# A change to a kernel

A Trainium2 kernel in raw Bass. Each change is traced through the code before it is run; then its result is given, and at the end why.

## The inputs

The reference program's inputs, by name, type and shape:

~~~text
x: float32 [16, 64, 256]
ctx_2048: float32 [16, 64, 256]
pos_BxS2: int32 [16, 64]
itok_BxS_4096_4607: int32 [16, 64]
mask_1xSxS2_ff0: float32 [1, 64, 64]
g_xattn: float32 [4]
g_ffn: float32 [4]
L0_xattn_Wi: float32 [768, 16]
L0_xattn_bi: float32 [16]
L0_xattn_Wf: float32 [768, 16]
L0_xattn_bf: float32 [16]
L0_xattn_ln_scale: float32 [256]
L0_ffn_w_gate: float32 [1024, 256]
L0_ffn_w_up: float32 [1024, 256]
L0_ffn_w_down: float32 [256, 1024]
L1_xattn_Wq: float32 [64, 64]
L1_xattn_bq: float32 [64]
L1_xattn_Wk: float32 [64, 64]
L1_xattn_bk: float32 [64]
L1_xattn_Wv: float32 [64, 64]
L1_xattn_bv: float32 [64]
L1_xattn_Wo: float32 [64, 64]
L1_xattn_bo: float32 [64]
L1_ffn_router_w: float32 [256, 8]
L1_ffn_gate_w: float32 [8, 256, 512]
L1_ffn_up_w: float32 [8, 256, 512]
L1_ffn_down_w: float32 [8, 512, 256]
L2_xattn_Wq: float32 [256, 2048]
L2_xattn_bq: float32 [2048]
L2_xattn_Wk: float32 [256, 512]
L2_xattn_bk: float32 [512]
L2_xattn_Wv: float32 [256, 512]
L2_xattn_bv: float32 [512]
L2_xattn_Wo: float32 [2048, 256]
L2_xattn_qn_w: float32 [128]
L2_xattn_kn_w: float32 [128]
L2_ffn_gate_w: float32 [16, 256]
L2_ffn_expert_up_w: float32 [16, 352, 256]
L2_ffn_expert_down_w: float32 [16, 256, 176]
L2_ffn_shared_up_w: float32 [704, 256]
L2_ffn_shared_down_w: float32 [256, 352]
L3_xattn_Wq: float32 [2048, 256]
L3_xattn_Wk: float32 [512, 256]
L3_xattn_Wv: float32 [512, 256]
L3_xattn_Wo: float32 [256, 2048]
L3_xattn_q_norm_w: float32 [128]
L3_xattn_k_norm_w: float32 [128]
L3_ffn_w_gate_up: float32 [2048, 256]
L3_ffn_w_proj: float32 [256, 1024]
~~~

## The kernel

This version passes the check below. Parts that the changes do not touch are left out, as marked.

~~~python
from contextlib import ExitStack
import numpy as np
import concourse.bass as bass
from concourse import mybir
F32 = mybir.dt.float32
BF16 = mybir.dt.bfloat16
I32 = mybir.dt.int32
ALU = mybir.AluOpType
ACT = mybir.ActivationFunctionType
AX = mybir.AxisListType
P = 128
B, S, D = 16, 64, 256
N = B * S
NT = N // P
KC = D // P
# ... lines 16 to 29 left out
        self.nc, self.at, self.end = nc, start, end
    def __call__(self, name, shape, dt):
        size = int(np.prod(shape[1:])) * (2 if dt == BF16 else 4)
        self.at = (self.at + 63) // 64 * 64
# ... lines 34 to 42 left out
def program(nc, a, stages=8):
    ctx = ExitStack()
    with ctx:
# ... lines 46 to 56 left out
        identf = sb("ident_f32", [P, P])
        identb = sb("ident_bf16", [P, P], BF16)
        onesf = sb("ones_f32", [P, P])
# ... lines 60 to 69 left out
        ps = ctx.enter_context(nc.psum_tensor("psum", [P, 8, 512], F32))
# ... lines 71 to 105 left out
        def ln_dve(e):
# ... lines 107 to 114 left out
            for i in range(NT):
                e.tensor_scalar(yt[:, i, :], xt[:, i, :], mv[:, i, 0:1], rstd[:, i:i + 1],
                                ALU.subtract, ALU.mult).then_inc(y_ready, 1)
        def turn_pe(e, turn, src, ln=0):
# ... lines 119 to 125 left out
        def turn_act(e, turn, hi, full=None):
            for b in range(4):
# ... lines 128 to 131 left out
                e.activation(hi[:, cc, th * HALF:(th + 1) * HALF], ps[:, b, :], ACT.Copy).then_inc(yTh_ready, 1)
# ... lines 133 to 142 left out
        def setup_sync(e):
            e.dma_start(identf[:, :], a["ident"]).then_inc(loaded, 16)
            e.dma_start(gates[:, 0:4], a["g_xattn"].unsqueeze(0).broadcast_to([P, 4])).then_inc(loaded, 16)
            e.dma_start(gates[:, 4:8], a["g_ffn"].unsqueeze(0).broadcast_to([P, 4])).then_inc(loaded, 16)
# ... lines 147 to 161 left out
        def setup_dve(e):
            e.wait_ge(loaded, LOADED)
            e.tensor_copy(identb[:, :], identf[:, :]).then_inc(ident_ready, 1)
# ... lines 165 to 211 left out
        def l0_sync(e):
            e.dma_start(wg[:, :, :], a["l0_gates"].rearrange("(k p) n -> p k n", p=P)).then_inc(l0_in, 16)
            for r in range(2):
                e.dma_start(l0bi[16 * r:16 * r + 16, 0:1], a["l0_bi"].unsqueeze(1)).then_inc(l0_in, 16)
                e.dma_start(l0bi[32 + 16 * r:48 + 16 * r, 1:2], a["l0_bf"].unsqueeze(1)).then_inc(l0_in, 16)
            e.dma_start(l0rows[0:32, :, :], a["l0_rows"].unsqueeze(0).broadcast_to([32, 2, N])).then_inc(l0_in, 16)
# ... lines 218 to 220 left out
            e.dma_start(lnsc[:, :], a["l0_ln_scale"].unsqueeze(0).broadcast_to([P, D])).then_inc(l0_in, 16)
        L0_IN = 16 * 10
        def l0_pe(e):
# ... lines 224 to 226 left out
            for half in range(2):
                s = slice(half * HALF, (half + 1) * HALF)
                n = 0
                for kc in range(6):
                    src = (yTh, yTl) if kc < KC else (cTh, cTl)
# ... lines 232 to 274 left out
        def l0_act(e):
# ... lines 276 to 279 left out
            e.activation(T_[0:32, :], T_[0:32, :], ACT.Ln, bias=1.0).then_inc(l0_l, 1)
            e.wait_ge(l0_m, 1)
            e.activation(T_[:, 0:256], ps[:, 4, 0:256], ACT.Exp, scale=-1.0).then_inc(l0_e, 1)
            for i in range(NT):
# ... lines 284 to 286 left out
                e.activation(Pm[:, :, :], ps[:, 0:2, :], ACT.Exp).then_inc(l0_p, 1)
# ... lines 288 to 298 left out
        def l0_dve(e):
            e.wait_ge(l0_in, L0_IN)
            dve_step(e, e.tensor_copy(wgh[:, :, :], wg[:, :, :]))
            e.tensor_tensor(wgl[:, :, :], wg[:, :, :], wgh[:, :, :], ALU.subtract).then_inc(l0_w, 1)
# ... lines 303 to 353 left out
            full = [P, NT, NH0, DH0]
# ... lines 355 to 427 left out
        def f0_pe(e):
            e.wait_ge(f0_su, 1)
            e.matmul(ps[:, 7, 0:3], onesf[:, :], f0c[:, 0:3], start=True, stop=True).then_inc(f0_tot, 1)
# ... lines 431 to 474 left out
        def f0_act(e):
            for cc in range(KC):
                e.wait_ge(f0_xp, cc + 1)
                e.activation(f0xT[:, cc, :], psb[:, cc, :], ACT.Copy).then_inc(f0_xT, 1)
# ... lines 479 to 483 left out
            for i in range(NT):
# ... lines 485 to 487 left out
                e.activation(f0zT[:, i % 2, :, :], psb[:, 4 + i % 2, :].rearrange("p (j t) -> p j t", j=FJ), ACT.Copy).then_inc(f0_zt, 1)
# ... lines 489 to 564 left out
        def f0_pool(e):
            for n, (src, dst, h) in enumerate(((f0A, f0Z, 4), (f0Z, f0A, 2), (f0A, f0Z, 1))):
# ... lines 567 to 569 left out
                e.tensor_tensor(w[:, :, 1, :], v[:, :, 0, :], v[:, :, 1, :], ALU.subtract).then_inc(f0_bf, 1)
# ... lines 571 to 638 left out
        def c1_sync(e):
# ... lines 640 to 642 left out
            e.dma_start(c1bv[:, :], a["c1_bv"].unsqueeze(0).broadcast_to([P, P])).then_inc(c1_in, 16)
# ... lines 644 to 651 left out
        def c1_pe(e):
            e.wait_ge(c1_in, C1_IN)
            e.wait_ge(c1_z, 1)
            def project(what, i):
# ... lines 656 to 659 left out
                else:
                    w, src = (0, yt) if what == "q" else (2, ct)
# ... lines 662 to 687 left out
            def scores(u, j):
# ... lines 689 to 756 left out
        def c1_act(e):
            def hi(n):
# ... lines 759 to 761 left out
                e.activation(c1Ph[:, n % 4, :, :], c1P[:, n % 4, :, :], ACT.Copy).then_inc(c1_ph, 1)
            def stacks(u):
# ... lines 764 to 766 left out
                e.activation(c1QK[:, u % 3, :, :], ps[:, 6, :].rearrange("p (r t) -> p r t", r=2), ACT.Copy).then_inc(c1_qk, 1)
            def exponentials(n):
# ... lines 769 to 771 left out
                e.activation(c1P[:, n % 4, :, :], ps[:, 2 + n % 3, :].rearrange("p (k t) -> p k t", k=2), ACT.Exp,
                             scale=float(1.0 / np.sqrt(np.float32(DH1)))).then_inc(c1_p, 1)
            for n in range(C1_SLOTS):
                for what, i in c1_jobs(n):
                    if what == "ot":
                        e.wait_ge(c1_full, c1_events["ot", i])
                        e.activation(c1T[:, :], ps[:, 7, 0:T1], ACT.Copy).then_inc(c1_read, 1)
# ... lines 779 to 789 left out
        def c1_dve(e):
# ... lines 791 to 847 left out
            for n in range(C1_SLOTS):
# ... lines 849 to 854 left out
                if n < H1:
                    e.wait_ge(c1_sm, n + 1)
                    e.tensor_reduce(c1M[:, u % 2, j, :], ps[:, n % 2, :].rearrange("p (q t) -> p q t", q=2), AX.X, ALU.max).then_inc(c1_mx, 1)
# ... lines 858 to 869 left out
        def c1_pool(e):
            for n in range(4 * U1):
# ... lines 872 to 874 left out
                e.tensor_tensor(c1Pl[:, n % 4, :, :], c1P[:, n % 4, :, :], c1Ph[:, n % 4, :, :], ALU.subtract).then_inc(c1_pl, 1)
# ... lines 876 to 885 left out
        def moe(tag, k, ln, turn, experts, chunks, group, route, use, loads_before):
# ... lines 887 to 938 left out
            def split_hi(e, q, s, it):
# ... lines 940 to 942 left out
                e.activation(wh[:, s, :], wr[:, s, :], ACT.Copy).then_inc(s_wh, 1)
            def split_lo(e, q, s, it):
# ... lines 945 to 947 left out
                e.tensor_tensor(wl[:, s, :], wr[:, s, :], wh[:, s, :], ALU.subtract).then_inc(s_wl, 1)
# ... lines 949 to 1005 left out
            def act(e):
# ... lines 1007 to 1009 left out
                e.activation(rt[:, 1, :], rt[:, 0, :], ACT.Exp, scale=(-1.0 if route is route_one else 1.0)).then_inc(s_ex, 1)
                for q in range(2):
                    split_hi(e, q, q, 0)
                def body(it):
                    for n_ in range(steps):
# ... lines 1015 to 1027 left out
                        e.activation(hh[:, n_ % hb, :], hf[:, n_ % hb, :], ACT.Copy).then_inc(s_hh, 1)
# ... lines 1029 to 1031 left out
            def dve(e):
# ... lines 1033 to 1039 left out
                src = ps[0:32, 5:7, :].rearrange("p a b -> p (a b)")
                for part in range(3):
                    dve_step(e, e.tensor_copy(c2_[:, :], src))
                    if part < 2:
                        dve_step(e, e.tensor_tensor(c1_[:, :], src, c2_[:, :], ALU.subtract))
                        src = c1_[:, :]
# ... lines 1046 to 1065 left out
            def pool(e):
                for q in range(2):
                    split_lo(e, q, q, 0)
                def body(it):
                    for n_ in range(steps):
# ... lines 1071 to 1079 left out
                        e.tensor_tensor(hl[:, n_ % hb, :], hf[:, n_ % hb, :], hh[:, n_ % hb, :], ALU.subtract).then_inc(s_hl, 1)
# ... lines 1081 to 1085 left out
        def route_one(e, lg, cw, rt, big, lvl, use):
# ... lines 1087 to 1091 left out
            dve_step(e, e.tensor_reduce(mx, l, AX.X, ALU.max))
            e.sem_inc(s_lx, 1)
            dve_step(e, e.tensor_tensor(eq, l, mx.unsqueeze(2).broadcast_to([P, NT, 8]), ALU.is_equal))
            dve_step(e, e.tensor_tensor(eq, eq, lvl[:, 0:8].unsqueeze(1).broadcast_to([P, NT, 8]), ALU.mult))
            dve_step(e, e.tensor_reduce(mm, eq, AX.X, ALU.max))
            dve_step(e, e.tensor_tensor(one, eq, mm.unsqueeze(2).broadcast_to([P, NT, 8]), ALU.is_equal))
# ... lines 1098 to 1101 left out
            dve_step(e, e.tensor_tensor(cw[:, :, 0:8], one, pr.unsqueeze(2).broadcast_to([P, NT, 8]), ALU.mult))
        def ranks(e, out, v, n, big, tri):
            full = [P, NT, n, n]
            gt, eq = (big[:, r, 0:NT * n * n].rearrange("p (t i j) -> p t i j", t=NT, i=n) for r in range(2))
            vi, vj = v.unsqueeze(3).broadcast_to(full), v.unsqueeze(2).broadcast_to(full)
            dve_step(e, e.tensor_tensor(gt, vj, vi, ALU.is_gt))
            dve_step(e, e.tensor_tensor(eq, vj, vi, ALU.is_equal))
            dve_step(e, e.tensor_tensor(eq, eq, tri.rearrange("p (i j) -> p i j", i=n).unsqueeze(1).broadcast_to(full), ALU.mult))
            dve_step(e, e.tensor_tensor(gt, gt, eq, ALU.add))
            dve_step(e, e.tensor_reduce(out, gt, AX.X, ALU.add))
        def route_grouped(e, lg, cw, rt, big, lvl, use):
# ... lines 1113 to 1119 left out
            dve_step(e, e.tensor_reduce(mx, l, AX.X, ALU.max))
            dve_step(e, e.tensor_tensor(rt[:, 0, :].rearrange("p (t n) -> p t n", t=NT), l, mx.unsqueeze(2).broadcast_to(t16), ALU.subtract))
            e.sem_inc(s_lx, 1)
            l4 = rt[:, 2, :].rearrange("p (t g n) -> p t g n", t=NT, g=4)
            dve_step(e, e.tensor_reduce(gm, l4, AX.X, ALU.max))
            ranks(e, gr, gm, 4, big, lvl[:, 8:24])
            dve_step(e, e.tensor_scalar(gk, gr, 2.0, None, ALU.is_lt))
            dve_step(e, e.tensor_copy(rt[:, 4, :].rearrange("p (t g n) -> p t g n", t=NT, g=4), gk.unsqueeze(3).broadcast_to(wide)))
# ... lines 1128 to 1134 left out
            dve_step(e, e.tensor_reduce(sm, pr, AX.X, ALU.add))
            dve_step(e, e.reciprocal(sm, sm))
            dve_step(e, e.tensor_tensor(pr, pr, sm.unsqueeze(2).broadcast_to(t16), ALU.mult))
            dve_step(e, e.tensor_tensor(pr, pr, sel, ALU.mult))
            dve_step(e, e.tensor_reduce(sm, pr, AX.X, ALU.add))
# ... lines 1140 to 1142 left out
            dve_step(e, e.tensor_tensor(cw[:, :, 0:16], pr, sm.unsqueeze(2).broadcast_to(t16), ALU.mult))
            dve_step(e, e.tensor_scalar(cw[:, :, 16], onesf[:, 0:NT], gates[:, 6:7], None, ALU.mult))
        SATURATED = float(24 * np.log(2))
        m1_sync, m1_pe, m1_act, m1_dve, m1_pool = moe("m1", 5, 4, 2, 8, 32, 4, route_one, 0, (0, 0, 0, 0))
        HQ, HK, HD = 16, 4, P
        QB = 4
        QN = QB * S
        TWO_PI_HI = 6.28125
        TWO_PI_LO = float(2 * np.pi - 6.28125)
        PI = 3.1415925
        def increments(rotary):
            nk = 4 if rotary else 2
# ... lines 1155 to 1162 stand in the diff
        def attention(tag, k, ln, turn, rotary, g):
            TK = 128 if rotary else 64
            nk = 4 if rotary else 2
            m = Map(nc, ARENA, END)
            wqh, wql = m(tag + "_wq_hi", [P, KC, HQ * HD], BF16), m(tag + "_wq_lo", [P, KC, HQ * HD], BF16)
            wkh, wkl = m(tag + "_wkv_hi", [P, 2, KC, HK * HD], BF16), m(tag + "_wkv_lo", [P, 2, KC, HK * HD], BF16)
            woh, wol = m(tag + "_wo_hi", [P, HQ, D], BF16), m(tag + "_wo_lo", [P, HQ, D], BF16)
            over_q = (m.at + 63) // 64 * 64
            qh, ql = m(tag + "_qT_hi", [P, 8, QB, P], BF16), m(tag + "_qT_lo", [P, 8, QB, P], BF16)
            qsq = m(tag + "_q_squares", [P, 8, QB, P], F32)
            over_qsq = m.at - HQ * QN * 4
            tkh, tkl = m(tag + "_tokens_hi", [P, KC, QB, P], BF16), m(tag + "_tokens_lo", [P, KC, QB, P], BF16)
            over_k = m.at
            kh, kl = m(tag + "_kT_hi", [P, HK, nk * P], BF16), m(tag + "_kT_lo", [P, HK, nk * P], BF16)
            vh, vl = m(tag + "_v_hi", [P, QB, HK * HD], BF16), m(tag + "_v_lo", [P, QB, HK * HD], BF16)
            over_v_end = m.at
            cols = m(tag + "_columns", [P, 32], F32)
            rk = m(tag + "_k_rstd", [P, nk * HK], F32)
            kss = m(tag + "_k_squares", [P, nk * HK], F32)
# ... lines 1182 to 1188 stand in the diff
                kc_, ks_ = m(tag + "_k_cos", [P, 2, N], F32), m(tag + "_k_sin", [P, 2, N], F32)
                qc_, qs_ = m(tag + "_q_cos", [P, N], F32), m(tag + "_q_sin", [P, N], F32)
            else:
                brow = m(tag + "_bias_rows", [P, 2, 512], F32)
                msk = m(tag + "_mask", [P, S], F32)
                vf = m(tag + "_v", [P, QB, 512], F32)
            def over(name, shape, dt, offset):
                return nc.alloc_sbuf_tensor_at(tag + name, shape, dt, offset=offset)
            raw = over("_w_f32", [P, 4096], F32, over_qsq)
            raw2 = over("_w_f32_kv", [P, 2048], F32, m.at)
            kf = over("_k", [P, nk, 512], F32, m.at)
            sc = over("_scores", [P, 3, 8 * TK], F32, m.at)
            ah = over("_outT_hi", [P, HQ, QN], BF16, over_qsq)
            al = over("_outT_lo", [P, HQ, QN], BF16, over_qsq + HQ * QN * 2)
            pth = over("_probsT_hi", [P, 2, 8 * TK], BF16, over_t1w)
            ptl = over("_probsT_lo", [P, 2, 8 * TK], BF16, over_t1w + 4 * 8 * TK)
            assert m.at + 3 * 8 * TK * 4 <= END and m.at + 8192 <= END, m.at
            s = attention_sems
            per = increments(rotary)
            before = {n: 4 * c for n, c in increments(False).items()} if rotary else {n: 0 for n in per}
            before.update({n: 0 for n in OUTSIDE} if not rotary else OUTSIDE)
            def wait(e, name, n):
                e.wait_ge(s[name], before[name] + n)
            HB = HK * HD
# ... lines 1213 to 1218 left out
            def at(name, e, it, n):
                wait(e, name, it * per[name] + n)
            def sync(e):
# ... lines 1222 to 1225 left out
                for dst, src in pieces:
                    e.dma_start(dst.rearrange("p (c n) -> p c n", c=KC), src).then_inc(s["loaded"], 16)
                e.dma_start(cols[:, 0:20], a[tag + "_cols"]).then_inc(s["loaded"], 16)
                if rotary:
                    for r, name in enumerate(("pos", "itok")):
                        e.dma_start(posi[:, r, :], a[name].unsqueeze(0).broadcast_to([P, N])).then_inc(s["loaded"], 16)
                else:
                    for r, name in enumerate(("_bk", "_bv")):
                        e.dma_start(brow[:, r, :], a[tag + name].unsqueeze(0).broadcast_to([P, 512])).then_inc(s["loaded"], 16)
# ... lines 1235 to 1238 left out
            loads = 16 * (6 if rotary else 8)
            if rotary:
# ... lines 1241 to 1243 left out
                tmp_r = over("_reduced", [P, 2, N], F32, over_q + 8 * N)
                assert over_k + 16 * N <= over_v_end
            def by_head(t, p_):
                return t[:, p_, :, :].rearrange("p b (h t) -> p h b t", h=2)
            def of_quarter(v):
                return v.rearrange("p (h b t) -> p h b t", h=2, b=QB)
            def of_bank(t, r, b):
                v = t[:, :, b * S:(b + 1) * S]
# ... lines 1252 to 1262 stand in the diff
                            at("kv_read", e, it, n - 1)
                        w = 0 if n < nk else 1
                        x = 0
                        for kk in range(KC):
                            if w == 0 and not rotary:
                                hi, lo = (yc[:, 0, kk, bass.ds((it * nk + n) * P, P)] for yc in (YCh, YCl))
                            else:
                                hi, lo = (t[:, kk, n % nk if rotary else n - nk, :] for t in (tkh, tkl))
# ... lines 1271 to 1274 left out
                    for p_ in range(8):
                        if p_ >= 2:
                            at("q_read", e, it, p_ - 1)
                        for h2 in range(2):
                            h = 2 * p_ + h2
                            x = 0
                            for kk in range(KC):
                                for l, r in ((wqh, YCh), (wql, YCh), (wqh, YCl)):
                                    ins = e.matmul(ps[:, 3 + p_ % 2, h2 * QN:(h2 + 1) * QN], l[:, kk, h * HD:(h + 1) * HD],
# ... lines 1284 to 1311 stand in the diff
                                                   start=(x == 0), stop=(x == 2))
                                    x += 1
                            ins.then_inc(s["scores"], 1)
                        if 1 <= x_ <= QB:
                            b = x_ - 1
                            at("probs", e, it, b + 1)
                            if b:
                                at("probsT_lo", e, it, b)
                            for c in range(8 * TK // P):
                                ins = e.transpose(ps[:, c // 4, (c % 4) * P:(c % 4 + 1) * P], sc[:, b % 3, c * P:(c + 1) * P], identf[:, :])
                            ins.then_inc(s["probsT"], 1)
                        if x_ >= 2:
                            b = x_ - 2
                            at("probsT_lo", e, it, b + 1)
                            if b:
                                at("outT_lo", e, it, b)
                            for p_ in range(8):
                                j = p_ // 2
                                if rotary:
                                    rows, c, r_, i_ = slice(0, P), p_, p_ // 4, p_ % 4
                                else:
                                    rows, c, r_, i_ = slice(64 * (p_ % 2), 64 * (p_ % 2) + 64), p_ // 2, p_ % 2, p_ // 2
                                o = ps[:, 3 + r_, i_ * P:(i_ + 1) * P]
                                x = 0
                                for l, r in ((vh, pth), (vl, pth), (vh, ptl)):
                                    ins = e.matmul(o, l[rows, b, j * HD:(j + 1) * HD], r[rows, b % 2, c * P:(c + 1) * P],
                                                   start=(x == 0), stop=(x == 2))
                                    x += 1
                            ins.then_inc(s["outT"], 1)
                    at("outT_lo", e, it, QB)
                    for t in range(QN // P):
                        x = 0
                        for h in range(HQ):
                            for l, r in ((ah, woh), (al, woh), (ah, wol)):
# ... lines 1346 to 1352 left out
            def act(e):
                turn_act(e, turn, YCh[:, 1, :, :])
                wait(e, "loaded", loads)
                for n, (dst, src) in enumerate(((wkh[:, 0, :, :], raw2[:, 0:1024]), (wkh[:, 1, :, :], raw2[:, 1024:2048]), (wqh[:, :, :], raw[:, :]))):
                    e.activation(dst, src.rearrange("p (c n) -> p c n", c=KC), ACT.Copy).then_inc(s["w_hi"], 1)
                wait(e, "raw_free", 16)
                e.activation(woh[:, :, :], raw[:, :].rearrange("p (h n) -> p h n", h=HQ), ACT.Copy).then_inc(s["w_hi"], 1)
                if rotary:
# ... lines 1361 to 1366 left out
                def body(it):
                    for b in range(QB):
                        if rotary:
                            at("k_proj", e, it, nk + b + 1)
                            e.activation(vh[:, b, :], ps[:, (nk + b) % 2, :], ACT.Copy).then_inc(s["v_hi"], 1)
                        else:
                            at("v_f", e, it, b + 1)
                            e.activation(vh[:, b, :], vf[:, b, :], ACT.Copy).then_inc(s["v_hi"], 1)
# ... lines 1375 to 1399 stand in the diff
                            q_hi(p_ - 1)
                    q_hi(7)
                    for t in range(nk):
# ... lines 1403 to 1420 stand in the diff
                            if b >= 2:
                                at("outT", e, it, b - 1)
                            nb = 8 * TK // 512
                            e.activation(pth[:, b % 2, :].rearrange("p (a c) -> p a c", a=nb), ps[:, 0:nb, :], ACT.Copy).then_inc(s["probsT_hi"], 1)
                        if x_ >= 2:
                            b = x_ - 2
                            at("outT", e, it, b + 1)
                            for r in range(2):
                                ins = e.activation(of_bank(ah, r, b), ps[:, 3 + r, :].rearrange("p (i h t) -> p i h t", i=4, h=2), ACT.Copy)
                            ins.then_inc(s["outT_hi"], 1)
                    at("outT_hi", e, it, QB)
                loop(e, body)
                finish(e, k)
            def dve(e):
                ln_dve(e)
                turn_dve(e, turn, YCh[:, 1, :, :], YCl[:, 1, :, :])
                wait(e, "loaded", loads)
                if rotary:
                    dve_step(e, e.tensor_copy(ang[:, :, :], posi[:, :, :]))
                    dve_step(e, e.tensor_scalar(ang[:, :, :], ang[:, :, :], cols[:, 4:5], None, ALU.mult))
# ... lines 1441 to 1452 left out
                    dve_step(e, e.tensor_scalar(cols[:, 6:7], cols[:, 1:2], cols[:, 5:6], None, ALU.mult))
                    dve_step(e, e.tensor_scalar(cols[:, 7:8], cols[:, 3:4], cols[:, 5:6], None, ALU.mult))
                    dve_step(e, e.tensor_scalar(qc_[:, :], kc_[:, 1, :], cols[:, 0:1], None, ALU.mult))
                    dve_step(e, e.tensor_scalar(qs_[:, :], ks_[:, 1, :], cols[:, 6:7], None, ALU.mult))
                    dve_step(e, e.tensor_scalar(kc_[:, :, :], kc_[:, :, :], cols[:, 2:3], None, ALU.mult))
                    dve_step(e, e.tensor_scalar(ks_[:, :, :], ks_[:, :, :], cols[:, 7:8], None, ALU.mult))
                else:
                    dve_step(e, e.tensor_scalar(cols[:, 18:19], cols[:, 16:17], cols[:, 17:18], None, ALU.mult))
                def body(it):
                    for yc, dst in ((YCh, tkh), (YCl, tkl)):
                        for r in range(2):
                            dve_q(e, it, e.tensor_scalar(dst[:, :, :, r * S:(r + 1) * S],
                                                         yc[:, r if rotary else 0, :, bass.ds(it * QN, QN)].rearrange("p c (b t) -> p c b t", b=QB),
                                                         1.0, None, ALU.mult))
                    e.sem_inc(s["tokens"], 1)
                    for t in range(nk):
                        at("k_proj", e, it, t + 1)
                        if rotary:
                            dve_q(e, it, e.tensor_copy(kf[:, t, :], ps[:, t % 2, :]))
                        else:
                            dve_q(e, it, e.tensor_tensor(kf[:, t, :], ps[:, t % 2, :], brow[:, 0, :], ALU.add))
                        e.sem_inc(s["kv_read"], 1)
                        dve_q(e, it, e.tensor_tensor(t1w[:, 0, :], kf[:, t, :], kf[:, t, :], ALU.mult))
                        dve_q(e, it, e.tensor_reduce(kss[:, t * HK:(t + 1) * HK], t1w[:, 0, :].rearrange("p (j d) -> p j d", j=HK), AX.X, ALU.add))
                    for b in range(QB):
                        n = nk + b
                        if rotary:
                            at("v_hi", e, it, b + 1)
                            dve_q(e, it, e.tensor_tensor(vl[:, b, :], ps[:, n % 2, :], vh[:, b, :], ALU.subtract))
                        else:
                            at("k_proj", e, it, n + 1)
                            dve_q(e, it, e.tensor_tensor(vf[:, b, :], ps[:, n % 2, :], brow[:, 1, :], ALU.add))
                            e.sem_inc(s["v_f"], 1)
                        e.sem_inc(s["kv_read"], 1)
                    dve_q(e, it, e.tensor_scalar(kss[:, :], kss[:, :], 1.0 / HD, 1e-6, ALU.mult, ALU.add))
                    rsqrt(e, lambda e_, i_: dve_q(e_, it, i_), rk[:, :], kss[:, :], [nk * HK])
                    for t in range(nk):
                        v = kf[:, t, :].rearrange("p (j d) -> p j d", j=HK)
                        dve_q(e, it, e.tensor_tensor(v, v, rk[:, t * HK:(t + 1) * HK].unsqueeze(2).broadcast_to([P, HK, HD]), ALU.mult))
                        e.sem_inc(s["k_norm"], 1)
                    for p_ in range(8):
                        at("q_f", e, it, p_ + 1)
                        if rotary:
                            tk = bass.ds(it * QN, QN)
                            if p_ >= 2:
                                at("q_lo", e, it, p_ - 1)
# ... lines 1499 to 1511 stand in the diff
                        if rotary:
                            v3 = "p (j a t) -> p j a t"
                            bc4 = [P, HK, 2, S]
                            b64 = bass.ds((it * QB + t) * S, S)
                            at("kT_shift", e, it, t + 1)
                            if t < 2:
# ... lines 1518 to 1524 stand in the diff
                                                         ks_[:, :, b64].unsqueeze(1).broadcast_to(bc4), ALU.mult))
                            dve_q(e, it, e.tensor_tensor(t1w[:, t % 2, :], t1w[:, t % 2, :], t2w[:, t % 2, :], ALU.add))
# ... lines 1527 to 1538 stand in the diff
                    nb = 8 * TK // 512
                    for x_ in range(QB + 3):
                        if x_ < QB:
                            b = x_
                            v = sc[:, b % 3, :].rearrange("p (h t) -> p h t", h=8)
# ... lines 1544 to 1556 stand in the diff
                            v = sc[:, b % 3, :].rearrange("p (h t) -> p h t", h=8)
                            at("exp_done", e, it, b + 1)
                            dve_q(e, it, e.tensor_reduce(ssm[:, b % 3, :], v, AX.X, ALU.add))
                            dve_q(e, it, e.reciprocal(ssm[:, b % 3, :], ssm[:, b % 3, :]))
                            e.sem_inc(s["sums"], 1)
                        if 2 <= x_ <= QB + 1:
                            b = x_ - 2
                            at("probsT_hi", e, it, b + 1)
                            dve_q(e, it, e.tensor_tensor(ptl[:, b % 2, :].rearrange("p (a c) -> p a c", a=nb), ps[:, 0:nb, :],
                                                         pth[:, b % 2, :].rearrange("p (a c) -> p a c", a=nb), ALU.subtract))
                            e.sem_inc(s["probsT_lo"], 1)
                        if x_ >= 3:
                            b = x_ - 3
                            at("outT_hi", e, it, b + 1)
                            for r in range(2):
                                ins = e.tensor_tensor(of_bank(al, r, b), ps[:, 3 + r, :].rearrange("p (i h t) -> p i h t", i=4, h=2),
                                                      of_bank(ah, r, b), ALU.subtract)
                                dve_q(e, it, ins)
                            e.sem_inc(s["outT_lo"], 1)
                    at("wo_psum", e, it, 1)
                    xv = xt[:, bass.ds(it * 2, 2), :]
                    dve_q(e, it, e.scalar_tensor_tensor(xv, ps[:, 5, :].rearrange("p (t d) -> p t d", t=2), gates[:, g:g + 1], xv, ALU.mult, ALU.add))
                counter = {"k": 0, "per": None}
                def dve_q(e_, it, ins):
                    counter["k"] += 1
                    ins.then_inc(s["step"], 1)
                    wait(e_, "step", it * per["step"] + counter["k"])
# ... lines 1584 to 1586 left out
            def pool(e):
                for n, (dst, hi, src) in enumerate(((wkl[:, 0, :, :], wkh[:, 0, :, :], raw2[:, 0:1024]), (wkl[:, 1, :, :], wkh[:, 1, :, :], raw2[:, 1024:2048]),
                                                    (wql[:, :, :], wqh[:, :, :], raw[:, :]))):
                    wait(e, "w_hi", n + 1)
                    e.tensor_tensor(dst, src.rearrange("p (c n) -> p c n", c=KC), hi, ALU.subtract).then_inc(s["w_lo"], 1)
                wait(e, "w_hi", 4)
                e.tensor_tensor(wol[:, :, :], raw[:, :].rearrange("p (h n) -> p h n", h=HQ), woh[:, :, :], ALU.subtract).then_inc(s["w_lo"], 1)
                wait(e, "w_lo", 4)
                def body(it):
                    if not rotary:
                        for b in range(QB):
                            at("v_hi", e, it, b + 1)
                            e.tensor_tensor(vl[:, b, :], vf[:, b, :], vh[:, b, :], ALU.subtract)
# ... lines 1600 to 1607 stand in the diff
                            at("kT_hi", e, it, t + 1)
                            e.tensor_tensor(kl[:, :, t * P:(t + 1) * P], t1w[:, t % 2, :].rearrange("p (j t) -> p j t", j=HK),
                                            kh[:, :, t * P:(t + 1) * P], ALU.subtract).then_inc(s["k_lo"], 1)
                    for b in range(QB):
                        v = sc[:, b % 3, :].rearrange("p (h t) -> p h t", h=8)
                        at("sums", e, it, b + 1)
                        e.tensor_tensor(v, v, ssm[:, b % 3, :].unsqueeze(2).broadcast_to([P, 8, TK]), ALU.mult).then_inc(s["probs"], 1)
                    at("probs", e, it, QB)
# ... lines 1616 to 1621 left out
        FI = 1024
# ... lines 1623 to 1665 left out
        def f3_pe(e):
            for b in range(6):
# ... lines 1668 to 1670 left out
                for j in range(8):
                    if b < 4:
                        src = f3t[:, b // 2, j * D + (b % 2) * P:j * D + (b % 2 + 1) * P]
                    else:
                        c, t = 4 * (b - 4) + j // 2, j % 2
                        src = f3t[:, 2, t * FI + c * P:t * FI + (c + 1) * P]
                    ins = e.transpose(psb[:, 4 + b % 4, j * P:(j + 1) * P], src, identb[:, :])
# ... lines 1678 to 1681 left out
            def down(n, c, half, b, first):
                e.wait_ge(f3_hl, n + 1)
                for j in range(4):
                    i = 4 * half + j
                    t = slice(j * P, (j + 1) * P)
                    e.matmul(ps[:, 6, i:i + 1], f3q[:, b, t], onesf[:, 0:1], start=(first and i == 0), stop=False, skip_group_check=True)
# ... lines 1688 to 1713 left out
        def f3_act(e):
# ... lines 1715 to 1719 left out
            for b in range(6):
                e.wait_ge(f3_tp, b + 1)
                src = psb[:, 4 + b % 4, :]
                if b < 4:
                    e.activation(f3T[:, b // 2, b % 2, :], src, ACT.Copy).then_inc(f3_te, 1)
                else:
                    e.activation(f3P[:, 4 * (b - 4):4 * (b - 3), :], src.rearrange("p (c d) -> p c d", d=D), ACT.Copy).then_inc(f3_te, 1)
            turn_act(e, 6, yTh)
            def body(it):
                fresh = isinstance(it, int)
                for n_ in range(F3_STEPS):
# ... lines 1731 to 1738 left out
                    e.activation(f3hh[:, n_, :], f3h[:, n_, :], ACT.Copy).then_inc(f3_hh, 1)
# ... lines 1740 to 1743 left out
        def f3_dve(e):
            ln_dve(e)
            for r in range(3):
# ... lines 1747 to 1749 left out
                sums, scale, limit = f3sc[:, r, :], f3sb[:, r, :], f3th[:, r, :]
# ... lines 1751 to 1781 left out
        def f3_pool(e):
            def body(it):
                fresh = isinstance(it, int)
                for n_ in range(F3_STEPS):
# ... lines 1786 to 1790 left out
                    e.tensor_tensor(f3hl[:, n_, :], f3h[:, n_, :], f3hh[:, n_, :], ALU.subtract).then_inc(f3_hl, 1)
# ... lines 1792 to 1830 left out
def constants():
# ... lines 1832 to 1850 left out
    turned = (d < 4)[:, None]
# ... lines 1852 to 1854 left out
    for g in range(4):
        for j in range(4):
            for k in range(8):
                src = 8 * (4 * g + j) + k
# ... lines 1859 to 1930 left out
~~~

## The check

Each version is built for the chip and then run in the instruction-level simulator with its race detector on. The run must end, and the outputs must be finite and agree with the reference within bounds. A version can fail by a data race, a semaphore race, a deadlock, NaN or inf, wrong values, a read of memory that it has not written, or a refusal by the build. The simulator fills memory that was never written with NaN and refuses most reads of bytes that still belong to an earlier tile. The race detector takes semaphore waits and drains, with what follows from them, as order. Queue order serves between TensorE's matmuls and transposes, except in the row-tile case below; on another engine it does not order a compute instruction's write after an earlier compute instruction's read, whatever the distance. It also counts as data races, when nothing orders them, two engines on one PSUM bank and 32-partition quadrant, reads included; two matmuls from different row tiles of one tiling mode into one bank and quadrant; and two Pool instructions in which different Q7 cores both read or both write the same 16 partitions, the cores being counted from each operand's start partition. A wait on an engine's compute instruction covers its earlier compute instructions. Most reads of SBUF or PSUM bytes last written under another tensor's name are refused, padding included.

## Change 1, to the kernel above

~~~diff
--- before.py
+++ after.py
@@ -1155,8 +1155,8 @@
             turned = nk if rotary else 0
             steps = 4 + 3 * nk + 4 + 1 + 11 + nk + 13 + (24 + 3 * nk + 4 * 8 if rotary else 8 + nk + 4 * 9) + 1
             return dict(tokens=1, k_proj=nk + QB, kv_read=nk + QB, v_f=QB, v_hi=QB, k_norm=nk, kT_psum=nk, kT_hi=nk, kT_read=nk,
-                        kT_shift=turned, kT_sum=turned, k_lo=nk, q_proj=8, q_f=8, q_read=8, q_sum=8, q_hi=8, q_lo=8, squares=1,
-                        scores=QB, scores_read=QB, shifted=QB, exp_done=QB, sums=QB, probs=QB, probsT=QB, probsT_hi=QB,
+                        kT_shift=turned, kT_sum=turned, k_lo=nk, q_proj=8, q_f=8, q_read=8, q_sum=8, q_hi=8, q_lo=8, squares=8,
+                        scores=QB, scores_read=(2 if rotary else 1) * QB, squares_read=1, maxed=QB if rotary else 0, shifted=QB, exp_done=QB, sums=QB, probs=QB, probsT=QB, probsT_hi=QB,
                         probsT_lo=QB, outT=QB, outT_hi=QB, outT_lo=QB, wo_psum=1, step=steps)
         OUTSIDE = dict(loaded=16 * 8, raw_free=16, w_hi=4, w_lo=4, quarter=4 * 5, tables=0)
         attention_sems = {n: sem("attention_" + n) for n in (*OUTSIDE, *increments(True))}
@@ -1182,7 +1182,8 @@
             rq = m(tag + "_q_rstd", [P, QB * 8], F32)
             qss = m(tag + "_q_square_sums", [P, QB * 8], F32)
             smx, ssm = m(tag + "_max", [P, 3, 8], F32), m(tag + "_sum", [P, 3, 8], F32)
-            f32w = m(tag + "_evacuated", [P, 2, 512], F32)
+            QF = 2 if rotary else 4
+            f32w = m(tag + "_evacuated", [P, QF, 512], F32)
             over_t1w = m.at
             t1w, t2w = m(tag + "_rope_a", [P, 2, 512], F32), m(tag + "_rope_b", [P, 2, 512], F32)
             if rotary:
@@ -1252,11 +1253,21 @@
                 if rotary:
                     return v.rearrange("p (r i h) t -> p r i h t", r=2, h=2)[:, r, :, :, :]
                 return v.rearrange("p (i r h) t -> p r i h t", r=2, h=2)[:, r, :, :, :]
+            def banks(b):
+                if rotary:
+                    return (6, 7) if b % 2 == 0 else (2, 5)
+                return (6 + b % 2,)
+            readers = 2 if rotary else 1
             def pe(e):
                 turn_pe(e, turn, yt, ln)
                 wait_yT(e, turn)
                 wait(e, "w_lo", 4)
                 def body(it):
+                    def squares(p_):
+                        at("q_sum", e, it, p_ + 1)
+                        for b in range(QB):
+                            ins = e.matmul(ps[:, 5, b * 8 + p_:b * 8 + p_ + 1], qsq[:, p_, b, :], onesf[:, 0:1], start=True, stop=True)
+                        ins.then_inc(s["squares"], 1)
                     at("tokens", e, it, 1)
                     for n in range(nk + QB):
                         if n >= 2:
@@ -1284,28 +1295,27 @@
                                                    r[:, 1, kk, bass.ds(it * QN, QN)], start=(x == 0), stop=(x == 5))
                                     x += 1
                         ins.then_inc(s["q_proj"], 1)
+                        if p_ >= 2:
+                            squares(p_ - 2)
                     for t in range(nk):
                         at("k_norm", e, it, t + 1)
-                        if t:
-                            at("kT_read", e, it, t)
+                        if t >= 3:
+                            at("kT_read", e, it, t - 2)
                         for j in range(HK):
-                            ins = e.transpose(ps[:, 2, j * P:(j + 1) * P], kf[:, t, j * HD:(j + 1) * HD], identf[:, :])
+                            ins = e.transpose(ps[:, t % 3, j * P:(j + 1) * P], kf[:, t, j * HD:(j + 1) * HD], identf[:, :])
                         ins.then_inc(s["kT_psum"], 1)
-                    at("q_f", e, it, 8)
-                    at("q_lo", e, it, 8)
-                    for b in range(QB):
-                        for p_ in range(8):
-                            ins = e.matmul(ps[:, 5, b * 8 + p_:b * 8 + p_ + 1], qsq[:, p_, b, :], onesf[:, 0:1],
-                                           start=True, stop=True)
-                    ins.then_inc(s["squares"], 1)
+                    squares(6)
+                    squares(7)
                     at("k_lo", e, it, nk)
                     for x_ in range(QB + 2):
                         if x_ < QB:
                             b = x_
-                            if b:
-                                at("scores_read", e, it, b)
+                            if b >= 2:
+                                at("scores_read", e, it, readers * (b - 1))
+                            elif rotary and b == 1:
+                                at("squares_read", e, it, 1)
                             for p_ in range(8):
-                                o = ps[:, 6 + (p_ * TK) // 512, (p_ * TK) % 512:(p_ * TK) % 512 + TK]
+                                o = ps[:, banks(b)[(p_ * TK) // 512], (p_ * TK) % 512:(p_ * TK) % 512 + TK]
                                 x = 0
                                 for l, r in ((qh, kh), (ql, kh), (qh, kl)):
                                     ins = e.matmul(o, l[:, p_, b, :], r[:, p_ // 2, b * TK:(b + 1) * TK],
@@ -1375,25 +1385,25 @@
                     def q_hi(p_):
                         if rotary:
                             at("q_sum", e, it, p_ + 1)
-                            src = t1w
+                            src = t1w[:, p_ % 2, :]
                         else:
-                            src = f32w
+                            src = f32w[:, p_ % QF, :]
                             at("q_f", e, it, p_ + 1)
-                        e.activation(by_head(qh, p_), of_quarter(src[:, p_ % 2, :]), ACT.Copy).then_inc(s["q_hi"], 1)
+                        e.activation(by_head(qh, p_), of_quarter(src), ACT.Copy).then_inc(s["q_hi"], 1)
                     for p_ in range(8):
                         at("q_proj", e, it, p_ + 1)
                         bank = ps[:, 3 + p_ % 2, :]
-                        if p_ >= 2:
-                            at("q_lo", e, it, p_ - 1)
+                        if rotary and p_ >= 2:
+                            at("q_sum", e, it, p_ - 1)
+                        if not rotary and p_ >= QF:
+                            at("q_lo", e, it, p_ - QF + 1)
                         if rotary:
-                            if p_ >= 2:
-                                at("q_read", e, it, p_ - 1)
                             e.activation(by_head(qsq, p_), of_quarter(bank), ACT.Square)
-                            e.activation(f32w[0:64, p_ % 2, :], ps[64:128, 3 + p_ % 2, :], ACT.Copy)
-                            e.activation(f32w[64:128, p_ % 2, :], ps[0:64, 3 + p_ % 2, :], ACT.Copy).then_inc(s["q_f"], 1)
+                            e.activation(f32w[0:64, p_ % QF, :], ps[64:128, 3 + p_ % 2, :], ACT.Copy)
+                            e.activation(f32w[64:128, p_ % QF, :], ps[0:64, 3 + p_ % 2, :], ACT.Copy).then_inc(s["q_f"], 1)
                         else:
                             for h2 in range(2):
-                                ins = e.activation(f32w[:, p_ % 2, h2 * QN:(h2 + 1) * QN], ps[:, 3 + p_ % 2, h2 * QN:(h2 + 1) * QN], ACT.Identity,
+                                ins = e.activation(f32w[:, p_ % QF, h2 * QN:(h2 + 1) * QN], ps[:, 3 + p_ % 2, h2 * QN:(h2 + 1) * QN], ACT.Identity,
                                                    bias=cols[:, 2 * p_ + h2:2 * p_ + h2 + 1])
                             ins.then_inc(s["q_f"], 1)
                         if p_:
@@ -1403,18 +1413,27 @@
                         at("kT_psum", e, it, t + 1)
                         if rotary:
                             if t >= 2:
-                                at("k_lo", e, it, t - 1)
-                            e.activation(f32w[0:64, t % 2, :], ps[64:128, 2, :], ACT.Copy)
-                            e.activation(f32w[64:128, t % 2, :], ps[0:64, 2, :], ACT.Copy).then_inc(s["kT_shift"], 1)
+                                at("kT_sum", e, it, t - 1)
+                            e.activation(f32w[0:64, t % 2, :], ps[64:128, t % 3, :], ACT.Copy)
+                            e.activation(f32w[64:128, t % 2, :], ps[0:64, t % 3, :], ACT.Copy).then_inc(s["kT_shift"], 1)
                             at("kT_sum", e, it, t + 1)
                             e.activation(kh[:, :, t * P:(t + 1) * P], t1w[:, t % 2, :].rearrange("p (j t) -> p j t", j=HK), ACT.Copy).then_inc(s["kT_hi"], 1)
                         else:
-                            e.activation(kh[:, :, t * P:(t + 1) * P], ps[:, 2, :].rearrange("p (j t) -> p j t", j=HK), ACT.Copy,
+                            e.activation(kh[:, :, t * P:(t + 1) * P], ps[:, t % 3, :].rearrange("p (j t) -> p j t", j=HK), ACT.Copy,
                                          scale=cols[:, 18:19]).then_inc(s["kT_hi"], 1)
                     for x_ in range(QB + 2):
                         if x_ < QB:
+                            first = 0
+                            if rotary:
+                                at("maxed", e, it, x_ + 1)
+                                for p_ in range(4):
+                                    c = x_ * 8 + p_
+                                    ins = e.activation(sc[:, x_ % 3, p_ * TK:(p_ + 1) * TK], ps[:, banks(x_)[0], p_ * TK:(p_ + 1) * TK], ACT.Exp,
+                                                       bias=smx[:, x_ % 3, p_:p_ + 1], scale=rq[:, c:c + 1])
+                                ins.then_inc(s["scores_read"], 1)
+                                first = 4 * TK
                             at("shifted", e, it, x_ + 1)
-                            e.activation(sc[:, x_ % 3, :], sc[:, x_ % 3, :], ACT.Exp).then_inc(s["exp_done"], 1)
+                            e.activation(sc[:, x_ % 3, first:], sc[:, x_ % 3, first:], ACT.Exp).then_inc(s["exp_done"], 1)
                         if 1 <= x_ <= QB:
                             b = x_ - 1
                             at("probsT", e, it, b + 1)
@@ -1499,13 +1518,13 @@
                             dve_q(e, it, e.tensor_tensor(t1w[:, p_ % 2, :].rearrange("p (h t) -> p h t", h=2), ps[:, 3 + p_ % 2, :].rearrange("p (h t) -> p h t", h=2),
                                                          qc_[:, tk].unsqueeze(1).broadcast_to([P, 2, QN]), ALU.mult))
                             e.sem_inc(s["q_read"], 1)
-                            dve_q(e, it, e.tensor_tensor(t2w[:, p_ % 2, :].rearrange("p (h t) -> p h t", h=2), f32w[:, p_ % 2, :].rearrange("p (h t) -> p h t", h=2),
+                            dve_q(e, it, e.tensor_tensor(t2w[:, p_ % 2, :].rearrange("p (h t) -> p h t", h=2), f32w[:, p_ % QF, :].rearrange("p (h t) -> p h t", h=2),
                                                          qs_[:, tk].unsqueeze(1).broadcast_to([P, 2, QN]), ALU.mult))
                             dve_q(e, it, e.tensor_tensor(t1w[:, p_ % 2, :], t1w[:, p_ % 2, :], t2w[:, p_ % 2, :], ALU.add))
                             e.sem_inc(s["q_sum"], 1)
                         else:
                             e.sem_inc(s["q_read"], 1)
-                            v = of_quarter(f32w[:, p_ % 2, :])
+                            v = of_quarter(f32w[:, p_ % QF, :])
                             dve_q(e, it, e.tensor_tensor(by_head(qsq, p_), v, v, ALU.mult))
                             e.sem_inc(s["q_sum"], 1)
                     for t in range(nk):
@@ -1518,7 +1537,7 @@
                                 at("q_lo", e, it, 7 + t)
                             else:
                                 at("k_lo", e, it, t - 1)
-                            dve_q(e, it, e.tensor_tensor(t1w[:, t % 2, :].rearrange(v3, j=HK, a=2), ps[:, 2, :].rearrange(v3, j=HK, a=2),
+                            dve_q(e, it, e.tensor_tensor(t1w[:, t % 2, :].rearrange(v3, j=HK, a=2), ps[:, t % 3, :].rearrange(v3, j=HK, a=2),
                                                          kc_[:, :, b64].unsqueeze(1).broadcast_to(bc4), ALU.mult))
                             e.sem_inc(s["kT_read"], 1)
                             dve_q(e, it, e.tensor_tensor(t2w[:, t % 2, :].rearrange(v3, j=HK, a=2), f32w[:, t % 2, :].rearrange(v3, j=HK, a=2),
@@ -1527,12 +1546,13 @@
                             e.sem_inc(s["kT_sum"], 1)
                         else:
                             at("kT_hi", e, it, t + 1)
-                            dve_q(e, it, e.scalar_tensor_tensor(kl[:, :, t * P:(t + 1) * P], ps[:, 2, :].rearrange("p (j t) -> p j t", j=HK), cols[:, 18:19],
+                            dve_q(e, it, e.scalar_tensor_tensor(kl[:, :, t * P:(t + 1) * P], ps[:, t % 3, :].rearrange("p (j t) -> p j t", j=HK), cols[:, 18:19],
                                                                 kh[:, :, t * P:(t + 1) * P], ALU.mult, ALU.subtract))
                             e.sem_inc(s["kT_read"], 1)
                             e.sem_inc(s["k_lo"], 1)
-                    at("squares", e, it, 1)
+                    at("squares", e, it, 8)
                     dve_q(e, it, e.tensor_scalar(qss[:, :], ps[:, 5, 0:32], 1.0 / HD, 1e-6, ALU.mult, ALU.add))
+                    e.sem_inc(s["squares_read"], 1)
                     rsqrt(e, lambda e_, i_: dve_q(e_, it, i_), rq[:, :], qss[:, :], [QB * 8])
                     dve_q(e, it, e.tensor_scalar(rq[:, :], rq[:, :], float(1.0 / np.sqrt(np.float32(HD))), None, ALU.mult))
                     full = [P, 8, TK]
@@ -1544,13 +1564,25 @@
                             at("scores", e, it, b + 1)
                             if b >= 3:
                                 at("probsT", e, it, b - 2)
-                            dve_q(e, it, e.tensor_tensor(v, ps[:, 6:6 + nb, :].rearrange("p a (h t) -> p (a h) t", t=TK),
-                                                         rq[:, b * 8:b * 8 + 8].unsqueeze(2).broadcast_to(full), ALU.mult))
-                            e.sem_inc(s["scores_read"], 1)
-                            if not rotary:
+                            scale = rq[:, b * 8:b * 8 + 8]
+                            if rotary:
+                                o, o2 = banks(b)
+                                dve_q(e, it, e.tensor_reduce(smx[:, b % 3, :].rearrange("p (a h) -> p a h", a=2),
+                                                             ps[:, o:o2 + 1:o2 - o, :].rearrange("p a (h t) -> p a h t", t=TK), AX.X, ALU.max))
+                                dve_q(e, it, e.scalar_tensor_tensor(smx[:, b % 3, :], smx[:, b % 3, :], -1.0, scale, ALU.mult, ALU.mult))
+                                e.sem_inc(s["maxed"], 1)
+                                for p_ in range(4, 8):
+                                    ins = e.tensor_scalar(v[:, p_, :], ps[:, o2, (p_ - 4) * TK:(p_ - 3) * TK], rq[:, b * 8 + p_:b * 8 + p_ + 1],
+                                                          smx[:, b % 3, p_:p_ + 1], ALU.mult, ALU.add)
+                                dve_q(e, it, ins)
+                                e.sem_inc(s["scores_read"], 1)
+                            else:
+                                dve_q(e, it, e.tensor_tensor(v, ps[:, banks(b)[0], :].rearrange("p (h t) -> p h t", t=TK),
+                                                             scale.unsqueeze(2).broadcast_to(full), ALU.mult))
+                                e.sem_inc(s["scores_read"], 1)
                                 dve_q(e, it, e.tensor_tensor(v, v, msk[:, :].unsqueeze(1).broadcast_to(full), ALU.add))
-                            dve_q(e, it, e.tensor_reduce(smx[:, b % 3, :], v, AX.X, ALU.max))
-                            dve_q(e, it, e.tensor_tensor(v, v, smx[:, b % 3, :].unsqueeze(2).broadcast_to(full), ALU.subtract))
+                                dve_q(e, it, e.tensor_reduce(smx[:, b % 3, :], v, AX.X, ALU.max))
+                                dve_q(e, it, e.tensor_tensor(v, v, smx[:, b % 3, :].unsqueeze(2).broadcast_to(full), ALU.subtract))
                             e.sem_inc(s["shifted"], 1)
                         if 1 <= x_ <= QB:
                             b = x_ - 1
@@ -1600,8 +1632,8 @@
                     for p_ in range(8):
                         at("q_hi", e, it, p_ + 1)
                         at("q_sum", e, it, p_ + 1)
-                        src = t1w if rotary else f32w
-                        e.tensor_tensor(by_head(ql, p_), of_quarter(src[:, p_ % 2, :]), by_head(qh, p_),
+                        src = t1w[:, p_ % 2, :] if rotary else f32w[:, p_ % QF, :]
+                        e.tensor_tensor(by_head(ql, p_), of_quarter(src), by_head(qh, p_),
                                         ALU.subtract).then_inc(s["q_lo"], 1)
                     if rotary:
                         for t in range(nk):
~~~

### Trace

1. The hunks, in order.
 - `increments`: `squares` 1 to 8, `scores_read` doubled for rotary, new `squares_read` and `maxed`.
 - Map: `f32w` has `QF` slots, 2 for rotary and 4 otherwise.
 - `banks(b)`: rotary (6,7) or (2,5); otherwise 6 or 7. `readers` is 2 or 1.
 - PE: `squares(p_)` is spread over the q loop; kT transposes go to bank `t % 3`; the waits on `q_f` 8 and `q_lo` 8 go; the `scores_read` waits are relaxed.
 - ACT: `f32w` waits become `q_sum` (rotary) or `q_lo` at distance `QF`; kT waits `kT_sum`; rotary Exp reads PSUM for four heads.
 - DVE: `f32w` slot and bank renames, `squares_read`, new rotary max and shift.
 - Pool: the `f32w` slot.

2. Counts. Rotary DVE steps per b were three before `shifted`; now they are reduce, `scalar_tensor_tensor` and the last of four `tensor_scalar`, three again. Non-rotary keeps four. `steps` therefore holds. `squares_read` rises once per trip in both modes, and `squares` eight times. `maxed` is 0 for non-rotary, so `before` is 0 for it in rotary. The counts agree.

3. Space. Non-rotary grows by 2 × 512 × 4 = 4096 bytes. Does it fit? The absolute total needs the unseen ARENA and END. Both variants start at the same ARENA, though, and rotary carries 24 KiB of cosine and sine tables and larger kT buffers, against 12.25 KiB of `brow`, `msk` and `vf`. Rotary does not grow, so non-rotary staying below it closes the point.

4. Does `f32w` get overwritten early? Rotary: ACT at p_=2 waits `q_sum` 1, which DVE increments after its `t2w` step reads slot 0. Non-rotary: p_=4 waits `q_lo` 1, and Pool's subtract of p_=0 reads slot 0 last, after `q_hi` and `q_sum`. At p_=7 the wait is `q_lo` 4. For rotary kT, t=0 follows `q_hi(7)`, which waits `q_sum` 8; t=2 waits `kT_sum` 1. These close.

5. kT banks. t=0,1 reuse banks 0,1 of the k and v projections. `k_norm` is incremented after DVE has read every v bank, and in rotary DVE waited on `v_hi` for ACT's read. t=3 goes to bank 0 and waits `kT_read` 1; DVE reads t=0 only after `kT_shift` 1, so both readers are done. Non-rotary has t=0,1 only. No conflict here.

6. Squares early. `squares(0)` waits `q_sum` 1. In rotary that follows `q_f` 1, which follows ACT's Square on the same engine; in non-rotary DVE itself wrote `qsq` before the increment. Bank 5 from the previous trip was read by DVE for `wo_psum` before `tokens` of the next trip, for which PE waits. Ordered.

7. Rotary scores banks. b=1 writes banks 2 and 5. Bank 2's kT reads precede `k_lo` 4; bank 5 waits `squares_read` 1. ACT reads bank 6 or 2 and DVE bank 7 or 5 once `maxed` has passed. `ps[:, 2:6:3, :]` selects banks 2 and 5. The shift equals −max·rq, and ACT evaluates func(scale·in+bias), so the arithmetic agrees.

8. `scores_read` now has two incrementing engines in rotary. Can b=2's wait for 2 be met by DVE(0) and DVE(1) with ACT(0) still reading bank 6? The counts alone allow it, since DVE takes b=1 before waiting for `exp_done`. However, at x_=1 PE already passed `at("probs", e, it, b + 1)` with b=0; Pool's `probs` follows `sums` 1, which follows `exp_done` 1, which follows ACT's read. So ACT(0), DVE(0) and DVE(1) are all ordered before that wait. b=3 is likewise covered by `probs` 2. The memory accesses close; a strict semaphore rule might dislike the sharing, but the wait is already met by ordered increments.

9. Removed block. The old PE code had `at("q_lo", e, it, 8)`. What did it order? The scores matmuls use `(qh, kh), (ql, kh), (qh, kl)`, and `ql` is written only by Pool: `e.tensor_tensor(by_head(ql, p_), ...).then_inc(s["q_lo"], 1)`. In rotary the remaining `at("k_lo", e, it, nk)` is incremented by Pool after its eight q subtractions, and a wait on an engine's compute instruction covers its earlier compute instructions. That case is closed.

10. Non-rotary: who increments `k_lo`? DVE, by `e.sem_inc(s["k_lo"], 1)` after the `scalar_tensor_tensor` into `kl`. That step waits `kT_hi` t+1 from ACT. ACT reaches kT after p_=7, whose strongest Pool wait is `q_lo` 7 − 4 + 1 = 4. DVE's non-rotary q branch waits on `q_f` only; its `q_lo` waits are under `if rotary`. PE's `squares(6)` and `squares(7)` wait `q_sum` 7 and 8, which are DVE increments.

11. Thus at x_=0 PE holds `q_lo` ≥ 4 at most. The b=0 loop has no wait, since `b >= 2` is false and the `elif` asks for rotary. It reads `ql[:, p_, 0, :]` for p_=4..7, whose Pool writes are `q_lo` 5..8. `by_head(ql, p_)` covers all four b, so b=0 is among those bytes. Nothing printed orders the two. The Trainium skill's overview says the engines run in parallel and synchronize only through semaphores, so queue position gives no order across PE and Pool.

12. Could an earlier wait cover it? `tokens`, `kv_read`, `q_read` and `k_norm` come from DVE before or during the q loop and carry no Pool progress beyond `q_lo` 4. The first later one carrying Pool's full progress is `probs` 1 at x_=1, after the scores of b=0 and b=1 are issued. The whole region of PE's body from the q loop to the scores is printed, so no unseen wait remains there.

13. Weighing: the missing order occurs in the non-rotary attention's first trip, on every schedule, as Pool write against TensorE read of `ql`. The shared `scores_read` is a weaker suspicion and met later, in rotary. Stale or unwritten `ql` values would be consequences of the same race. The forecast is a data race.

Verdict before the run: it fails with a data race (chance of passing: 5 in 100).

### Result

The version failed with a data race.

~~~text
RaceCondition: Single-core race (core 0)
READ(a2_qT_lo_138) without proper synchronization with prior op WRITE(a2_qT_lo_138) which is Pool instruction #249, but this READ is only synchronized with Pool instructions through #248.
Prior Instruction I-14483 :  PL TensorTensor wait:S[attention_q_sum]>=R[Pool_tmp_14479] out=[dt.bfloat16@a2_qT_lo_138_set+2048:[[4096, 128], [64, 2], [128, 4], [1, 64]]] in=[dt.float32@a2_evacuated_153_set:[[2048, 128], [1, 512]], dt.bfloat16@a2_qT_hi_137_set+2048:[[4096, 128], [64, 2], [128, 4], [1, 64]]] op=AluOpType.subtract  update:S[attention_q_lo]++1
Current Instruction I-5314 :  PE Matmult out=[dt.float32@psum_set+3328:[[4096, 128], [1, 64]]] in=[dt.bfloat16@a2_kT_hi_142_set+512:[[1024, 128], [1, 64]], dt.bfloat16@a2_qT_lo_138_set+2048:[[4096, 128], [1, 128]]] start_tensor_calc=False stop_tensor_calc=False tile_size=(128, 128) tile_position=(0, 0) 
~~~

## Trying a fix

Steps 10 to 12 found it: Pool #249 writes `ql` at +2048, `p_` = 4; PE's bank 6 matmul reads it, ordered only through #248, `q_lo` 4. A repair restores `q_lo` 8. Step 8's shared `scores_read` stays in doubt, and ACT's side needs `exp_done`.

~~~diff
--- before.py
+++ after.py
@@ -1157,5 +1157,5 @@
             return dict(tokens=1, k_proj=nk + QB, kv_read=nk + QB, v_f=QB, v_hi=QB, k_norm=nk, kT_psum=nk, kT_hi=nk, kT_read=nk,
                         kT_shift=turned, kT_sum=turned, k_lo=nk, q_proj=8, q_f=8, q_read=8, q_sum=8, q_hi=8, q_lo=8, squares=8,
-                        scores=QB, scores_read=(2 if rotary else 1) * QB, squares_read=1, maxed=QB if rotary else 0, shifted=QB, exp_done=QB, sums=QB, probs=QB, probsT=QB, probsT_hi=QB,
+                        scores=QB, scores_read=QB, squares_read=1, maxed=QB if rotary else 0, shifted=QB, exp_done=QB, sums=QB, probs=QB, probsT=QB, probsT_hi=QB,
                         probsT_lo=QB, outT=QB, outT_hi=QB, outT_lo=QB, wo_psum=1, step=steps)
         OUTSIDE = dict(loaded=16 * 8, raw_free=16, w_hi=4, w_lo=4, quarter=4 * 5, tables=0)
@@ -1258,5 +1258,4 @@
                     return (6, 7) if b % 2 == 0 else (2, 5)
                 return (6 + b % 2,)
-            readers = 2 if rotary else 1
             def pe(e):
                 turn_pe(e, turn, yt, ln)
@@ -1307,4 +1306,5 @@
                     squares(6)
                     squares(7)
+                    at("q_lo", e, it, 8)
                     at("k_lo", e, it, nk)
                     for x_ in range(QB + 2):
@@ -1312,5 +1312,7 @@
                             b = x_
                             if b >= 2:
-                                at("scores_read", e, it, readers * (b - 1))
+                                at("scores_read", e, it, b - 1)
+                                if rotary:
+                                    at("exp_done", e, it, b - 1)
                             elif rotary and b == 1:
                                 at("squares_read", e, it, 1)
@@ -1431,5 +1433,4 @@
                                     ins = e.activation(sc[:, x_ % 3, p_ * TK:(p_ + 1) * TK], ps[:, banks(x_)[0], p_ * TK:(p_ + 1) * TK], ACT.Exp,
                                                        bias=smx[:, x_ % 3, p_:p_ + 1], scale=rq[:, c:c + 1])
-                                ins.then_inc(s["scores_read"], 1)
                                 first = 4 * TK
                             at("shifted", e, it, x_ + 1)
~~~

`q_lo` 8 covers all eight Pool writes of `ql`, and Pool waits for nothing that PE issues after it, so no deadlock follows. `scores_read` becomes QB increments from DVE alone in both modes; ACT's reads of bank 6 or 2 precede its `exp_done` increment, already implied by `probs`. DVE steps and space stay unchanged. The remaining risk is the rotary path, which the first message may have hidden, and the unseen space bounds. Chance of passing: 85 in 100.

The patched version passed the check.

The run confirms that the patched version passes; it was not run on a chip. `q_lo` 8 cures the `ql` fault and gives up no other part of the change. In rotary it adds no order, since Pool's `k_lo` covers it. "ACT's side needs `exp_done`" is false: `probs` already orders ACT(0)'s read, as step 8 says. No message showed a race on `scores_read`, and no run tested its hunks alone.

## Why change 1 failed

A read on one engine needs a semaphore path from another engine's write; the code and the message show that it was missing. Before the change PE's `at("q_lo", e, it, 8)`, ahead of the squares and so of the scores, supplied it in both kinds of layer. A chip could be harmed too, since the Trainium skill's architecture page says engines run in parallel and synchronize only through semaphores; PE could read old or unwritten `ql`. How often that would happen there was not run.

The trace in hindsight. Steps 9 to 12 hold and decided it: the removed `q_lo` wait, `k_lo` coming from DVE in the non-rotary layer, and the remaining reach of `q_lo` 4. Step 8's doubt about `scores_read` being raised by two engines falls away by the code: the wait is already met by ordered increments. For a wait for at least a count, an increment that it did not count is safe when ordered after the wait or after the increments that it counted; DVE(1) needs neither here, since it is ordered before PE's wait by `probs` 1, as DVE(0) and ACT(0) are. The first run stopped at `ql`, and the patched version no longer shares that semaphore. Step 3 compared the two layer kinds because ARENA and END are not printed; the build went through.

To carry over. When a wait is removed as redundant, check in each variant of the code which engine increments the semaphore that is meant to replace it. Here `k_lo` carries all of Pool's `ql` writes in the rotary layer, but in the other it comes from DVE and reaches only `q_lo` 4.
